# A change to a kernel

A Trainium2 kernel in raw Bass. Each change is traced through the code before it is run; then its result is given, and at the end why.

## The inputs

The reference program's inputs, by name, type and shape:

~~~text
L0_attn_a_x: float32 [1, 2048, 128]
L0_attn_a_Wq: float32 [128, 128]
L0_attn_a_Wk: float32 [128, 128]
L0_attn_a_Wv: float32 [128, 128]
L0_attn_a_Wbeta: float32 [128, 16]
L0_attn_a_Wg: float32 [128, 128]
L0_attn_a_Wout: float32 [128, 128]
L0_attn_a_ln_g: float32 [128]
L0_attn_a_ln_b: float32 [128]
L0_attn_b_W_qkv: float32 [384, 128]
L0_attn_b_proj: float32 [16, 8, 128]
L0_attn_b_W_out: float32 [128, 128]
L0_attn_b_b_out: float32 [128]
L0_ffn_w_g: float32 [128, 8]
L0_ffn_c_fc: float32 [8, 128, 512]
L0_ffn_c_proj: float32 [8, 512, 128]
~~~

## The kernel

This version passes the check below. Parts that the changes do not touch are left out, as marked.

~~~python
from contextlib import ExitStack
import concourse.bass as bass
from concourse import mybir
F32 = mybir.dt.float32
F32R = mybir.dt.float32r
BF16 = mybir.dt.bfloat16
I32 = mybir.dt.int32
ALU = mybir.AluOpType
ACT = mybir.ActivationFunctionType
AX_X = mybir.AxisListType.X
P = 128
TOK = 2048
D = 128
NT = TOK // P
H = 16
HD = D // H
EPS = 1e-5
BK = 512
NB = TOK // BK
TB = BK // P
QKVB = 3 * D + H
CH = 1024
NCH = TOK // CH
NSTEP = NCH * HD
ND = 4
NE = 8
FF = 4 * D
NF = FF // P
CAP = 640
NS = CAP // P
HALF = CAP // 2
KT = 2 * NT
ROW = D + 2
FAR = 65536.0
NG = 4
GH = H // NG
GR = GH * HD
STK = 3 * GR + 1
F = 128
PAIR = 2 * HD + 2
NK = 2 * NT
NQ = 8 * NB
N_SLOT = NQ + 3 * NB - 5
def unit_slot(c, u):
    return 8 * c + u + max(0, c - 1) + 2 * max(0, c - 2) + (u > 4) * (c >= 1) + ((u > 1) + (u > 3)) * (c >= 2)
UNIT_AT = {unit_slot(c, u): (c, u) for c in range(NB) for u in range(8)}
OUT_AT = {unit_slot(c + 1, 4) + 1: c for c in range(NB - 1)}
ROUTE_AT = {unit_slot(c + 2, 1) + 1: c for c in range(NB - 2)}
RANK_AT = {unit_slot(c + 2, 3) + 1: c for c in range(NB - 2)}
def program(nc, x, Wq, Wk, Wv, Wbeta, Wg, Wout, ln_g, ln_b, W_qkv, proj, W_out, b_out, w_g, c_fc, c_proj, out):
    ctx = ExitStack()
    def sb(name, shape, dt=F32, stack=None):
        return (stack or ctx).enter_context(nc.sbuf_tensor(name, shape, dt))
    def sem(name):
        return ctx.enter_context(nc.semaphore(name))
    with ctx:
        ps = ctx.enter_context(nc.psum_tensor("ps", [P, 8, BK], F32))
# ... lines 58 to 60 left out
        ident = sb("ident", [P, P])
        ones_bf = sb("ones_bf", [P, P], BF16)
        minus_bf = sb("minus_bf", [P, P], BF16)
        before_bf = sb("before_bf", [P, P], BF16)
        after_bf = sb("after_bf", [P, P], BF16)
        later_tile = sb("later_tile", [P, 2 * NE, TB])
        low_first = sb("low_first", [P, TB, NE])
        base_share = sb("base_share", [P, 4, NE], BF16)
        minus_one = sb("minus_one", [P, 1])
        eps_col = sb("eps_col", [P, 1])
        stats = sb("stats", [P, NT, 6])
        mv = sb("mv", [P, NT, 2])
        std = sb("std", [P, NT])
        rstd = sb("rstd", [P, NT])
        shift = sb("shift", [P, NT])
        wg_sb = sb("wg_sb", [P, NE])
        cproj_sb = sb("cproj_sb", [P, NE, NF, D])
        bout_all = sb("bout_all", [P, D])
        empty_rows = sb("empty_rows", [P, NS, ROW])
        wvT = sb("wvT", [P, D])
        wkT = sb("wkT", [P, D])
        wqT = sb("wqT", [P, D])
        woT = sb("woT", [P, D])
        slots_x = [nc.dram_tensor(f"slots_x{k}", [NE * CAP, ROW], F32).ap() for k in range(2)]
        chosen_y = [nc.dram_tensor(f"chosen_y{k}", [KT * P, D], F32).ap() for k in range(2)]
        with ExitStack() as a:
            wall = sb("wall", [P, QKVB], F32, a)
            wgate = sb("wgate", [P, D], F32, a)
            wout = sb("wout", [P, D], F32, a)
            lng = sb("lng", [P, 1], F32, a)
            lnb = sb("lnb", [P, 1], F32, a)
# ... lines 92 to 167 left out
        ln_stat, ln_mv, ln_std, ln_rstd, ln_shift, ln_out = (
            sem(n) for n in ("ln_stat", "ln_mv", "ln_std", "ln_rstd", "ln_shift", "ln_out"))
# ... lines 170 to 195 left out
        pstklo_ready = sem("pstklo_ready")
        mixed = sem("mixed")
        v2_mm, k2_mm, q2_mm, v2_ready = (sem(n) for n in ("v2_mm", "k2_mm", "q2_mm", "v2_ready"))
        khi2_ready, klo2_ready, qhi2_ready, qlo2_ready = (
            sem(n) for n in ("khi2_ready", "klo2_ready", "qhi2_ready", "qlo2_ready"))
        stk_in = [sem(f"stk_in{c}") for c in range(NB)]
        pstk_ready, stk_ones, aug_made, bias_added = (
            sem(n) for n in ("pstk_ready", "stk_ones", "aug_made", "bias_added"))
        f_mm, f_exp, f_ready, kv_mm = (sem(n) for n in ("f_mm", "f_exp", "f_ready", "kv_mm"))
        kv_copied, kv_turned, kvl_ready, at_mm, at_ready = (
            sem(n) for n in ("kv_copied", "kv_turned", "kvl_ready", "at_mm", "at_ready"))
        at_turned, den_ready, rden_ready, att_ready, att_turned, attT_ready, o2_mm, xres_b = (
            sem(n) for n in ("at_turned", "den_ready", "rden_ready", "att_ready", "att_turned",
                             "attT_ready", "o2_mm", "xres_b"))
        stored = sem("stored")
        N_CONST = 7
        block = ctx.enter_context(nc.Block())
        x_t = x.rearrange("a (t p) d -> p (a t) d", p=P)
        out_t = out.rearrange("a (t p) d -> p (a t) d", p=P)
        flat = lambda ap: ap.rearrange("p a b -> p (a b)")
        rooted = lambda n, c: {2: 2, 3: 2 + NB, 4: 2 + 2 * NB}[n] + c + 1
        pair_of = lambda n: slice(2 * ((NK + n) % 3), 2 * ((NK + n) % 3) + 2)
        def freed(n):
            if n < 0:
                return f_ready, NK + n + 1
            if n in UNIT_AT:
                c, u = UNIT_AT[n]
                return f_ready, NK + 8 * c + u + 1
            if n in OUT_AT:
                return xres_b, OUT_AT[n] + 1
            if n in ROUTE_AT:
                return logit_used, NB + ROUTE_AT[n] + 1
            return rank_used, NB + RANK_AT[n] + 1
        @block.sync
        def _(sp):
            for c in range(NB):
# ... lines 232 to 249 left out
            def clear_y(k, j):
                sp.dma_start(chosen_y[k][j * P:(j + 4) * P, :].rearrange("(j p) d -> p j d", p=P),
                             empty_rows[:, 0:4, 0:D]).then_inc(y_clear, 16)
            for j in range(0, KT, 4):
                clear_y(0, j)
            def experts(k):
                if k == 0:
                    sp.wait_ge(xres_a, NB)
                else:
                    for c in range(NB):
                        sp.wait_ge(stk_in[c], 2 * 16 * 3 * NG)
                sp.dma_start(cfc_sb[:], c_fc.rearrange("e d f -> d e f")).then_inc(cfc_in, 16)
                if k == 0:
                    for j in range(0, KT, 4):
                        clear_y(1, j)
                sp.wait_ge(scattered, 16 * KT * (k + 1))
                for e in range(NE):
                    b = e % 2
                    if e == 2 and k == 0:
                        sp.wait_ge(zeroed, 2)
                        for r in range(3):
                            for a_ in range(GH):
                                row = GR * r + HD * a_
                                sp.dma_start(projf[row:row + HD, :, a_ * F:(a_ + 1) * F],
                                             proj.rearrange("(g a) d f -> a d g f", a=GH)[a_]).then_inc(proj_in, 16)
                    if e >= 2:
                        sp.wait_ge(xe_turned, k * NE + e - 1)
                        sp.wait_ge(y_to_ready, k * NE + e - 1)
                    sp.dma_start(flat(xe[:, b, :, :]),
                                 slots_x[k][e * CAP:(e + 1) * CAP, :].rearrange("(p s) d -> p (s d)", s=NS)
                                 ).then_inc(xe_in[b], 16)
                for b in range(2):
                    sp.wait_ge(ye_out[b], 16 * NS * (NE // 2) * (k + 1))
                if k == 0:
                    sp.wait_ge(pstklo_ready, 1)
                for c in range(NB):
                    j = TB * c
                    sp.dma_start(got[:, j:j + TB, :],
                                 chosen_y[k][j * P:(j + TB) * P, :].rearrange("(j p) d -> p j d", p=P)
                                 ).then_inc(got_in[c], 16)
            experts(0)
            def stack(c, n):
                for g in range(NG):
                    for r, half in enumerate((0, 1, 0)):
                        sp.dma_start(stk[GR * r:GR * (r + 1), c, g, :].bitcast(F32),
                                     part[GR * g:GR * (g + 1), n, half, c * BK:(c + 1) * BK].bitcast(F32)
                                     ).then_inc(stk_in[c], 16)
# ... lines 297 to 311 left out
        def _(pool):
            pool.memset(empty_rows[:, :, 0:D], 0.0)
            pool.memset(empty_rows[:, :, D + 1:ROW], 0.0)
            pool.memset(empty_rows[:, :, D:D + 1].bitcast(I32), int(FAR)).then_inc(zeroed, 1)
            pool.memset(ident[:], 0.0)
            pool.memset(before_bf[:], -1.0)
# ... lines 318 to 355 left out
            def decay_product(n):
                pool.wait_ge(krep_out, n // 2 + 1)
                if n >= ND:
                    pool.wait_ge(scan_done, n - ND + 1)
                c = n // HD
                pool.tensor_tensor(decay[:, n % ND, :], krep_sb[:], bkT[:, c * CH:(c + 1) * CH],
                                   ALU.mult).then_inc(product_pool, 1)
            def read_product(n):
                c, i = divmod(n, HD)
                pool.wait_ge(scan_done, n + 1)
                if c:
                    pool.wait_ge(out_ready, (c - 1) * 2 + i // 4 + 1)
                pool.tensor_tensor(read[:, i, :], state[:, i, :], qT[:, c * CH:(c + 1) * CH],
                                   ALU.mult).then_inc(read_ready, 1)
            decay_product(1)
            for n in range(0, NSTEP, 2):
# ... lines 372 to 377 left out
            def experts(k):
                if k == 0:
                    pool.wait_ge(xres_a, 1)
                    pool.iota(rows_x[:, :, D].bitcast(I32), [[P, KT]], base=0,
                              channel_multiplier=1).then_inc(ids_made, 1)
                    pool.wait_ge(ids_made, 1)
                    pool.wait_ge(slots_clear, 16 * NE * 2)
                def scatter(kk, c):
                    for t in range(TB):
                        pool.indirect_dma_start(
                            out=slots_x[k], out_offset=bass.IndirectOffsetOnAxis(ap=put_at[:, c, kk, t:t + 1], axis=0),
                            in_=rows_x[:, kk * NT + c * TB + t, :], in_offset=None, bounds_check=NE * CAP - 1,
                            oob_is_err=False).then_inc(scattered, 16)
                for c in range(NB):
                    pool.wait_ge(index_ready, k * NB + c + 1)
                    pool.wait_ge(scattered, 16 * (k * KT + 2 * TB * c))
                    scatter(0, c)
                    pool.wait_ge(rows_made, k * NB + c + 1)
                    scatter(1, c)
                    if k == 0 and c == NB - 1:
                        pool.wait_ge(xres_a, NB)
                        pool.memset(projf[:], 0.0).then_inc(zeroed, 1)
                if k == 0:
                    pool.memset(kvl[:], 0.0)
                    for a_ in range(2):
                        pool.memset(vaug[:, :, :, (HD + 1) * a_ + HD:(HD + 1) * (a_ + 1)], 1.0)
                    pool.memset(vaug[:, :, :, PAIR:32], 0.0).then_inc(aug_made, 1)
                    pool.wait_ge(aug_made, 1)
                    pool.memset(pstk[3 * GR:STK, :, :].bitcast(F32), 1.0).then_inc(stk_ones, 1)
                    pool.wait_ge(stk_ones, 1)
                    pool.memset(stk[3 * GR:STK, :, :, :].bitcast(F32), 1.0).then_inc(stk_ones, 1)
                    pool.wait_ge(stk_ones, 2)
                pool.wait_ge(y_clear, 2 * 16 * KT // 4)
                for e in range(NE):
                    b = e % 2
                    s = k * NE + e
                    pool.wait_ge(y_to_ready, s + 1)
                    for i in range(NS):
                        if i in (0, 2):
                            pool.wait_ge(ye_ready, 2 * s + 1 + i // 2)
                        pool.indirect_dma_start(
                            out=chosen_y[k], out_offset=bass.IndirectOffsetOnAxis(ap=y_to[:, b, i:i + 1], axis=0),
                            in_=ye[:, b, i * D:(i + 1) * D], in_offset=None, bounds_check=KT * P - 1,
                            oob_is_err=False).then_inc(ye_out[b], 16)
            experts(0)
            pool.wait_ge(w_in, 16 * 10)
            for t in range(NT):
                pool.wait_ge(ln_out, 3 * NT + t + 1)
                ins = pool.tensor_tensor(xres[:, t, :], xres[:, t, :], bout_all[:], ALU.add)
                if t % TB == TB - 1:
                    ins.then_inc(bias_added, 1)
            experts(1)
        @block.scalar
        def _(act):
            copy = lambda o, i: act.activation(o, i, ACT.Copy)
            def layer_norm(n):
                act.wait_ge(ln_mv, NT * (n + 1))
                act.activation(std[:], mv[:, :, 1], ACT.Sqrt, bias=eps_col[:]).then_inc(ln_std, 1)
            def turned(n):
                for c in range(NB):
                    act.wait_ge(xn_turned, NB * n + c + 1)
                    copy(xnT[:, c * BK:(c + 1) * BK], ps[:, c, :]).then_inc(xnT_ready, 1)
            act.wait_ge(const_made, N_CONST)
            layer_norm(0)
            act.wait_ge(wT_mm, 1)
            for n, w in enumerate((wqT, wkT, wvT, woT)):
                copy(w[:], ps[:, 4, n * D:(n + 1) * D]).then_inc(wT_ready, 1)
# ... lines 445 to 461 left out
            def one_minus(n):
                if n % 2:
                    act.wait_ge(product_pool, n // 2 + 1)
                else:
                    act.wait_ge(krep_used, n + 2)
                act.activation(decay[:, n % ND, :], decay[:, n % ND, :], ACT.Identity, scale=-1.0,
                               bias=1.0).then_inc(decay_ready, 1)
            def krep_copy(n):
                act.wait_ge(krep_ready, n + 1)
                if n >= 2:
                    act.wait_ge(product_pool, n // 2)
                act.activation(krep_sb[:], flat(ps[:, 0:2, :]), ACT.Copy).then_inc(krep_out, 1)
            def oT_copy(c):
                act.wait_ge(out_ready, c * 2 + 2)
                copy(oT[:, c * CH:(c + 1) * CH], flat(ps[:, 6:8, :])).then_inc(oT_ready, 1)
            krep_copy(1)
            one_minus(0)
            for n in range(0, NSTEP, 2):
                one_minus(n + 1)
                if n + 2 < NSTEP:
                    one_minus(n + 2)
                    krep_copy(n + 3)
                if n >= HD and n % HD == 4:
                    oT_copy(n // HD - 1)
            oT_copy(NCH - 1)
# ... lines 487 to 489 left out
                act.activation(qT[:, c * BK:(c + 1) * BK], ps[:, 4 + c, :], ACT.Silu).then_inc(gate_ready, 1)
            for c in range(NB):
                act.wait_ge(o_turned, c + 1)
                copy(otok[:, TB * c:TB * c + TB, :].rearrange("p t (r m) -> p t r m", m=4),
                     ps[:, c, :].rearrange("p (t m r) -> p t r m", t=TB, m=4)).then_inc(otok_ready, 1)
            layer_norm(1)
            for c in range(NB):
                act.wait_ge(xn_turned, NB + c + 1)
                act.activation(bkT[:, c * BK:(c + 1) * BK], ps[:, c, :], ACT.Identity, scale=lng[:],
                               bias=lnb[:]).then_inc(nT_ready, 1)
            def ln_root(n, c):
                act.wait_ge(ln_mv, NT * n + TB * (c + 1))
                act.activation(std[:, TB * c:TB * c + TB], mv[:, TB * c:TB * c + TB, 1], ACT.Sqrt,
                               bias=eps_col[:]).then_inc(ln_std, 1)
            def ln_rows(n, c):
                act.wait_ge(ln_shift, (n // 2 - 1) * NB + c + 1)
                if n == 4 and c == 0:
                    act.wait_ge(scattered, 16 * KT)
                for t in range(TB * c, TB * c + TB):
                    act.activation(rows_x[:, t, 0:D], xres[:, t, :], ACT.Identity, scale=rstd[:, t:t + 1],
                                   bias=shift[:, t:t + 1]).then_inc(ln_out, 1)
            def second_rows(n, c):
                act.wait_ge(ln_out, NT * n + TB * (c + 1))
                copy(rows_x[:, NT + TB * c:NT + TB * c + TB, 0:D],
                     rows_x[:, TB * c:TB * c + TB, 0:D]).then_inc(rows_made, 1)
            def turned_rows(n, c, bank):
                act.wait_ge(xn_turned, NB * n + c + 1)
                copy(xnT[:, c * BK:(c + 1) * BK], ps[:, bank, :]).then_inc(xnT_ready, 1)
            def stack_proj():
                act.wait_ge(proj_in, 16 * 3 * GH)
                copy(flat(pstk[0:3 * GR, :, :]), flat(projf[:])).then_inc(pstk_ready, 1)
            def experts(k):
                for e in range(NE):
                    b = e % 2
                    s = k * NE + e
                    act.wait_ge(xe_in[b], 16 * (s // 2 + 1))
                    if s >= 2:
                        act.wait_ge(ye_ready, 2 * (s - 1))
                    act.activation(slot_w[:, b, :], xe[:, b, :, D + 1], ACT.Tanh, scale=0.5).then_inc(share_ready, 1)
                    if s == 2:
                        stack_proj()
                    for f in range(NF):
                        act.wait_ge(h_mm, s * NF + f + 1)
                        if f == 0 and s >= 2:
                            act.wait_ge(ye_mm, 2 * (s - 1))
                        act.activation(hT[:, b, f, :].rearrange("p (a n) -> p a n", a=2),
                                       ps[:, 2 + 2 * (f % 2):4 + 2 * (f % 2), 0:HALF],
                                       ACT.Gelu).then_inc(h_ready, 1)
                for b in range(2):
                    act.wait_ge(ye_out[b], 16 * NS * (NE // 2) * (k + 1))
                if k == 0:
                    act.wait_ge(pstklo_ready, 1)
                for c in range(NB):
                    j = NT + TB * c
                    act.dma_start(got[:, j:j + TB, :],
                                  chosen_y[k][j * P:(j + TB) * P, :].rearrange("(j p) d -> p j d", p=P)
                                  ).then_inc(got_in[c], 16)
# ... lines 547 to 568 left out
            def feature_exp(g, pair):
                act.wait_ge(f_mm, g + 1)
                if g >= 3:
                    act.wait_ge(f_ready, g - 2)
                act.activation(expo[:, g % 3, :], flat(ps[:, pair, :]), ACT.Exp,
                               bias=minus_one[:]).then_inc(f_exp, 1)
            def copy_at(c, gp):
                act.wait_ge(at_mm, 4 * c + 2 * gp + 2)
                if c >= 2:
                    act.wait_ge(at_turned, 2 * (c - 2) + gp + 1)
                copy(at_sb[:, c % 2, gp, :], ps[:, 6 + gp, :]).then_inc(at_ready, 1)
            def copy_attT(c, bank):
                act.wait_ge(att_turned, c + 1)
                if c:
                    act.wait_ge(o2_mm, c)
                copy(attT[:], ps[:, bank, :]).then_inc(attT_ready, 1)
            act.wait_ge(mixed, NB)
            for g in range(NK + 2):
                feature_exp(g, pair_of(g - NK))
            act.wait_ge(kv_mm, NK)
            copy(kv_sb[:], ps[:, 6:8, 0:2 * F]).then_inc(kv_copied, 1)
            for n in range(2, N_SLOT):
                if n in UNIT_AT:
                    c, u = UNIT_AT[n]
                    feature_exp(NK + 8 * c + u, pair_of(n))
                    if u == 2 and c:
                        copy_at(c - 1, 1)
                    if u == 5:
                        copy_at(c, 0)
                        if c:
                            ln_root(4, c - 1)
                    if u == 7 and c:
                        ln_rows(4, c - 1)
                elif n in OUT_AT:
                    copy_attT(OUT_AT[n], pair_of(n).start)
                elif n in ROUTE_AT:
                    turned_rows(4, ROUTE_AT[n], pair_of(n).start)
                    second_rows(4, ROUTE_AT[n])
            copy_at(NB - 1, 1)
            turned_rows(4, NB - 2, 0)
            second_rows(4, NB - 2)
            copy_attT(NB - 1, 2)
            ln_root(4, NB - 1)
            ln_rows(4, NB - 1)
            turned_rows(4, NB - 1, 0)
            second_rows(4, NB - 1)
            experts(1)
        @block.vector
        def _(dve):
            def layer_norm(n, src, dst):
                for t in range(NT):
                    if n == 0 and t % TB == 0:
                        dve.wait_ge(x_in[t // TB], 16)
                    if n == 1 and t % TB == 0:
                        dve.wait_ge(otok_ready, t // TB + 1)
                    dve.bn_stats(stats[:, t, :], src[:, t, :]).then_inc(ln_stat, 1)
                for t in range(NT):
                    dve.wait_ge(ln_stat, NT * n + t + 1)
                    dve.bn_aggr(mv[:, t, :], stats[:, t, :]).then_inc(ln_mv, 1)
                dve.wait_ge(ln_std, n + 1)
                dve.reciprocal(rstd[:], std[:]).then_inc(ln_rstd, 1)
                dve.wait_ge(ln_rstd, n + 1)
                for t in range(NT):
                    dve.tensor_scalar(dst[:, t, :], src[:, t, :], mv[:, t, 0:1], rstd[:, t:t + 1],
                                      ALU.subtract, ALU.mult).then_inc(ln_out, 1)
            layer_norm(0, xres, xn)
            dve.wait_ge(sel_made, 1)
# ... lines 636 to 641 left out
            for c in range(NB):
                tt = slice(TB * c, TB * c + TB)
                dve.wait_ge(norm_ready, c + 1)
                dve.tensor_scalar(rnorm[:, tt, :], rnorm[:, tt, :], 1e-12, None, ALU.max).then_inc(rn_clamped, 1)
                dve.wait_ge(rn_clamped, c + 1)
                dve.reciprocal(rnorm[:, tt, :], rnorm[:, tt, :]).then_inc(rn_ready, 1)
                dve.wait_ge(rn_ready, c + 1)
                qk = raw[:, tt, 0:2 * D].rearrange("p t (g d) -> p t g d", d=HD)
                dve.tensor_tensor(qk, qk, rnorm[:, tt, :].unsqueeze(3).broadcast_to((P, TB, 2 * H, HD)),
                                  ALU.mult).then_inc(unit_ready, 1)
            dve.wait_ge(beta_ready, 1)
            for c in range(NB):
                tt = slice(TB * c, TB * c + TB)
                dve.wait_ge(unit_ready, c + 1)
                dve.tensor_tensor(bk[:, tt, :].rearrange("p t (h d) -> p t h d", d=HD),
                                  raw[:, tt, D:2 * D].rearrange("p t (h d) -> p t h d", d=HD),
                                  beta[:, tt, :].unsqueeze(3).broadcast_to((P, TB, H, HD)),
                                  ALU.mult).then_inc(bk_ready, 1)
            for c in range(NB):
                cc = slice(c * BK, (c + 1) * BK)
# ... lines 662 to 668 left out
            def decay_product(n):
                c = n // HD
                dve.wait_ge(krep_ready, n + 1)
                if n >= ND:
                    dve.wait_ge(scan_done, n - ND + 1)
                dve.tensor_tensor(decay[:, n % ND, :], flat(ps[:, 0:2, :]), bkT[:, c * CH:(c + 1) * CH],
                                  ALU.mult).then_inc(krep_used, 2)
            def update(n):
                c = n // HD
                bank = flat(ps[:, 2 + 2 * (n % 2):4 + 2 * (n % 2), :])
                dve.wait_ge(vrep_ready, n + 1)
                dve.tensor_tensor(bank, bank, bkT[:, c * CH:(c + 1) * CH], ALU.mult).then_inc(update_ready, 1)
            def scan(n):
                i = n % HD
                dve.wait_ge(decay_ready, n + 1)
                dve.wait_ge(update_ready, n + 1)
                if n >= HD:
                    dve.wait_ge(read_ready, n - HD + 1)
                dve.tensor_tensor_scan(out=state[:, i, :], data0=decay[:, n % ND, :],
                                       data1=flat(ps[:, 2 + 2 * (n % 2):4 + 2 * (n % 2), :]),
                                       initial=state[:, i, CH - 1:CH], op0=ALU.mult,
                                       op1=ALU.add).then_inc(scan_done, 1)
            decay_product(0)
            for n in range(0, NSTEP, 2):
# ... lines 693 to 695 left out
                scan(n)
                update(n + 1)
                scan(n + 1)
            steps = [0]
            def link(ins):
                steps[0] += 1
                ins.then_inc(route_step, 1)
                dve.wait_ge(route_step, steps[0])
            def ln_stats(n, c):
                for t in range(TB * c, TB * c + TB):
                    dve.bn_stats(stats[:, t, :], xres[:, t, :]).then_inc(ln_stat, 1)
                for t in range(TB * c, TB * c + TB):
                    dve.wait_ge(ln_stat, NT * n + t + 1)
                    dve.bn_aggr(mv[:, t, :], stats[:, t, :]).then_inc(ln_mv, 1)
            def ln_scale(n, c):
                tt = slice(TB * c, TB * c + TB)
                dve.wait_ge(ln_std, rooted(n, c))
                dve.reciprocal(rstd[:, tt], std[:, tt]).then_inc(ln_rstd, 1)
                dve.wait_ge(ln_rstd, rooted(n, c))
                dve.scalar_tensor_tensor(out=shift[:, tt], in0=mv[:, tt, 0], scalar=-1.0, in1=rstd[:, tt],
                                         op0=ALU.mult, op1=ALU.mult).then_inc(ln_shift, 1)
            def choose(k, c, lg):
                wide = lambda ap: ap.unsqueeze(2).broadcast_to((P, TB, NE))
                by_tile = lambda kk: chosen[:, c, kk, :, :].rearrange("p e t -> p t e")
                dve.wait_ge(logit_mm, k * NB + c + 1)
                for kk, src in enumerate((lg, lg2[:])):
                    link(dve.tensor_reduce(top[:, kk, :], src, AX_X, ALU.max))
                    link(dve.tensor_tensor(ranked[:], src, wide(top[:, kk, :]), ALU.is_equal))
                    link(dve.tensor_tensor(ranked[:], ranked[:], low_first[:], ALU.mult))
                    link(dve.tensor_reduce(best[:, kk, :], ranked[:], AX_X, ALU.max))
                    link(dve.tensor_tensor(by_tile(kk), ranked[:], wide(best[:, kk, :]), ALU.is_equal))
                    if kk == 0:
                        dve.scalar_tensor_tensor(out=lg2[:], in0=by_tile(0), scalar=-1e30, in1=lg, op0=ALU.mult,
                                                 op1=ALU.add).then_inc(logit_used, 1)
                        dve.wait_ge(logit_used, k * NB + c + 1)
                dve.tensor_tensor_scan(out=upto[:, c % 2, :, :, :].rearrange("p k e t -> p (k e t)"),
                                       data0=flat(later_tile[:]),
                                       data1=chosen[:, c, :, :, :].rearrange("p k e t -> p (k e t)"),
                                       initial=0.0, op0=ALU.mult, op1=ALU.add).then_inc(chosen_ready, 1)
                for kk in range(2):
                    dve.tensor_tensor(rows_x[:, kk * NT + TB * c:kk * NT + TB * c + TB, D + 1], top[:, kk, :],
                                      top[:, 1 - kk, :], ALU.subtract)
            def begin_counts(k):
                dve.tensor_copy(carry[:], base_share[:]).then_inc(carry_ready, 1)
                dve.wait_ge(carry_ready, k * (NB + 1) + 1)
            def locate(k, c, ranks):
                dve.wait_ge(rank_mm, k * NB + c + 1)
                for kk in range(2):
                    ins = dve.tensor_tensor(
                        table[:, 2 * kk:2 * kk + 2, :, :], ranks[:, 2 * kk:2 * kk + 2, :, :],
                        chosen[:, c, kk, :, :].rearrange("p e t -> p t e").unsqueeze(1).broadcast_to((P, 2, TB, NE)),
                        ALU.mult)
                ins.then_inc(rank_used, 1)
                dve.wait_ge(rank_used, k * NB + c + 1)
                link(dve.tensor_reduce(place[:, c, :, :], table[:], AX_X, ALU.add))
                link(dve.tensor_scalar(dropped[:], place[:, c, 1:3, :], float(CAP), FAR, ALU.is_ge, ALU.mult))
                dve.tensor_tensor(put_at[:, c, :, :], place[:, c, 0:4:3, :], dropped[:],
                                  ALU.add).then_inc(index_ready, 1)
                upto_last = upto[:, c % 2, :, :, TB - 1]
                link(dve.tensor_tensor(carry[:, 0:3, :], carry[:, 0:3, :],
                                       upto_last[:, 0:1, :].broadcast_to((P, 3, NE)), ALU.add))
                dve.tensor_tensor(carry[:, 2, :], carry[:, 2, :], upto_last[:, 1, :], ALU.add)
                dve.tensor_tensor(carry[:, 3, :], carry[:, 3, :], upto_last[:, 1, :],
                                  ALU.subtract).then_inc(carry_ready, 1)
                dve.wait_ge(carry_ready, k * (NB + 1) + c + 2)
            layer_norm(1, otok, otok)
            for c in range(NB):
                cc = slice(c * BK, (c + 1) * BK)
                dve.wait_ge(nT_ready, c + 1)
                dve.wait_ge(gate_ready, c + 1)
                dve.tensor_tensor(gated[:, cc], bkT[:, cc], qT[:, cc], ALU.mult).then_inc(gated_ready, 1)
            def add_a(c):
                dve.wait_ge(y_mm, c + 1)
                rows = flat(xres[:, TB * c:TB * c + TB, :])
                dve.tensor_tensor(rows, ps[:, 4 + c, :], rows, ALU.add).then_inc(xres_a, 1)
                dve.wait_ge(xres_a, c + 1)
            begin_counts(0)
# ... lines 773 to 782 left out
            def experts(k):
                def turned_in(e):
                    b = e % 2
                    s = k * NE + e
                    dve.wait_ge(xe_turned, s + 1)
                    if s >= 2:
                        dve.wait_ge(h_mm, (s - 1) * NF)
                    dve.tensor_copy(xeT[:, b, :], flat(ps[:, 0:2, :])[:, 0:CAP]).then_inc(xeT_ready, 1)
                turned_in(0)
                for e in range(NE):
                    b = e % 2
                    s = k * NE + e
                    if e + 1 < NE:
                        turned_in(e + 1)
                    if s == 3:
                        dve.wait_ge(pstk_ready, 1)
                        low = slice(2 * GR, 3 * GR)
                        dve.tensor_tensor(flat(pstk[low, :, :]), flat(projf[low, :, :]), flat(pstk[low, :, :]).bitcast(F32),
                                              ALU.subtract).then_inc(pstklo_ready, 1)
                    if s >= 2:
                        dve.wait_ge(ye_out[b], 16 * NS * (s // 2))
                    dve.wait_ge(share_ready, s + 1)
                    dve.tensor_scalar(slot_w[:, b, :], slot_w[:, b, :], 0.5, 0.5, ALU.mult, ALU.add)
                    dve.wait_ge(xe_in[b], 16 * (s // 2 + 1))
                    dve.tensor_copy(y_to[:, b, :], xe[:, b, :, D].bitcast(I32)).then_inc(y_to_ready, 1)
                    dve.wait_ge(y_to_ready, s + 1)
                    for n, (i0, i1) in enumerate(((0, 2), (2, NS))):
                        dve.wait_ge(ye_mm, 2 * s + n + 1)
                        dve.tensor_tensor(ye[:, b, i0 * D:i1 * D].rearrange("p (i d) -> p i d", d=D),
                                          ps[:, 6 + n, 0:(i1 - i0) * D].rearrange("p (i d) -> p i d", d=D),
                                          slot_w[:, b, i0:i1].unsqueeze(2).broadcast_to((P, i1 - i0, D)),
                                          ALU.mult).then_inc(ye_ready, 1)
            def mix(k, c):
                dve.wait_ge(got_in[c], 32 * (k + 1))
                first = flat(got[:, TB * c:TB * c + TB, :])
                dve.tensor_tensor(first, first, flat(got[:, NT + TB * c:NT + TB * c + TB, :]),
                                  ALU.add).then_inc(mix_first, 1)
                dve.wait_ge(mix_first, k * NB + c + 1)
                rows = flat(xres[:, TB * c:TB * c + TB, :])
                dve.tensor_tensor(rows, rows, first, ALU.add).then_inc(mixed, 1)
            experts(0)
            def stats_chunk(c):
                dve.wait_ge(mixed, c + 1)
                for t in range(TB * c, TB * c + TB):
                    dve.bn_stats(stats[:, t, :], xres[:, t, :]).then_inc(ln_stat, 1)
                for t in range(TB * c, TB * c + TB):
                    dve.wait_ge(ln_stat, 3 * NT + t + 1)
                    dve.bn_aggr(mv[:, t, :], stats[:, t, :]).then_inc(ln_mv, 1)
            def norm_chunk(c):
                tt = slice(TB * c, TB * c + TB)
                dve.wait_ge(ln_std, rooted(3, c))
                dve.reciprocal(rstd[:, tt], std[:, tt]).then_inc(ln_rstd, 1)
                dve.wait_ge(ln_rstd, rooted(3, c))
                for t in range(TB * c, TB * c + TB):
                    dve.tensor_scalar(xn[:, t, :], xres[:, t, :], mv[:, t, 0:1], rstd[:, t:t + 1],
                                      ALU.subtract, ALU.mult).then_inc(ln_out, 1)
            def low_part(c, n, hi_ready, lo_ready):
                cc = slice(c * BK, (c + 1) * BK)
                dve.wait_ge(hi_ready, c + 1)
                dve.tensor_tensor(part[:, n, 1, cc], ps[:, 4 + 2 * n + c % 2, :], part[:, n, 0, cc].bitcast(F32),
                                  ALU.subtract).then_inc(lo_ready, 1)
# ... lines 844 to 856 left out
            def feature(g, pair):
                dve.wait_ge(f_exp, g + 1)
                if 4 <= g < NK + 4:
                    dve.wait_ge(kv_mm, g - 3)
                elif g >= NK + 4:
                    dve.wait_ge(at_mm, (g - NK - 4) // 2 + 1)
                dve.scalar_tensor_tensor(out=feat[:, g % 4, :], in0=expo[:, g % 3, :], scalar=1.0,
                                         in1=flat(ps[:, pair, :]), op0=ALU.min,
                                         op1=ALU.max).then_inc(f_ready, 1)
            def divide(c, gp):
                n = 2 * c + gp
                dve.wait_ge(at_turned, n + 1)
                if c >= 2:
                    dve.wait_ge(att_turned, c - 1)
                rows = ps[:, 6 + gp, :].rearrange("p (t r) -> p t r", r=32)
                pairs = rows[:, :, 0:PAIR].rearrange("p t (a e) -> p t a e", a=2)
                dve.tensor_scalar(den[:, gp, :, :], pairs[:, :, :, HD], 1e-8, None, ALU.add).then_inc(den_ready, 1)
                dve.wait_ge(den_ready, n + 1)
                dve.reciprocal(rden[:, gp, :, :], den[:, gp, :, :]).then_inc(rden_ready, 1)
                dve.wait_ge(rden_ready, n + 1)
                for a_ in range(2):
                    ins = dve.tensor_tensor(
                        att[:, c % 2, :, gp * 64:(gp + 1) * 64].rearrange("p t (g a d) -> p t g a d", a=2, d=HD)[:, :, :, a_, :],
                        rows.rearrange("p (t g) r -> p t g r", g=4)[:, :, :, 9 * a_:9 * a_ + HD],
                        rden[:, gp, :, a_].rearrange("p (t g) -> p t g", g=4).unsqueeze(3).broadcast_to((P, TB, 4, HD)),
                        ALU.mult)
                ins.then_inc(att_ready, 1)
            def add_b(c, bank):
                dve.wait_ge(o2_mm, c + 1)
                dve.wait_ge(bias_added, c + 1)
                rows = flat(xres[:, c * TB:(c + 1) * TB, :])
                dve.tensor_tensor(rows, ps[:, bank, :], rows, ALU.add).then_inc(xres_b, 1)
                dve.wait_ge(xres_b, c + 1)
            for g in range(NK + 2):
                feature(g, pair_of(g - NK))
            dve.wait_ge(kv_turned, 1)
            dve.wait_ge(aug_made, 1)
            heads = ps[:, 6, :].rearrange("p (q a g r) -> p q a g r", q=2, a=2, g=4)
            for a_ in range(2):
                cols = slice((HD + 1) * a_, (HD + 1) * (a_ + 1))
                dve.tensor_copy(kvl[:, :, a_, :, cols], heads[:, :, a_, :, cols]).then_inc(kvl_ready, 1)
            logits_in = lambda bank: ps[:, bank, 0:TB * NE].rearrange("p (t e) -> p t e", e=NE)
            ranks_in = lambda bank: ps[:, bank, P:2 * P].rearrange("p (r t e) -> p r t e", r=4, e=NE)
            begin_counts(1)
            for n in range(2, N_SLOT):
                if n in UNIT_AT:
                    c, u = UNIT_AT[n]
                    feature(NK + 8 * c + u, pair_of(n))
                    if u == 2 and c:
                        divide(c - 1, 1)
                    if u == 6 and c:
                        ln_scale(4, c - 1)
                    if u == 7:
                        divide(c, 0)
                elif n in OUT_AT:
                    add_b(OUT_AT[n], pair_of(n).start + 1)
                    ln_stats(4, OUT_AT[n])
                elif n in ROUTE_AT:
                    choose(1, ROUTE_AT[n], logits_in(pair_of(n).start + 1))
                elif n in RANK_AT:
                    locate(1, RANK_AT[n], ranks_in(pair_of(n).start))
            divide(NB - 1, 1)
            choose(1, NB - 2, logits_in(1))
            add_b(NB - 1, 3)
            ln_stats(4, NB - 1)
            locate(1, NB - 2, ranks_in(4))
            ln_scale(4, NB - 1)
            choose(1, NB - 1, logits_in(1))
            locate(1, NB - 1, ranks_in(4))
            experts(1)
            for c in range(NB):
                mix(1, c)
        @block.tensor
        def _(pe):
            def mm(o, lhsT, rhs, start=True, stop=True, **kw):
                return pe.matmul(o, lhsT, rhs, start=start, stop=stop, **kw)
            def turn(n, base):
                src = otok if n == 1 else xn
                for t in range(NT):
                    pe.wait_ge(ln_out, NT * base + t + 1)
                    ins = pe.transpose(ps[:, t // TB, (t % TB) * P:(t % TB + 1) * P], src[:, t, :], ident[:])
                    if t % TB == TB - 1:
                        ins.then_inc(xn_turned, 1)
# ... lines 940 to 967 left out
            def repeat(n, bank, hi, lo, done):
                c, i = divmod(n, HD)
                for h in range(2):
                    cols = slice(c * CH + h * BK, c * CH + (h + 1) * BK)
                    mm(ps[:, bank + h, :], sel[:, i, :], hi[:, cols], stop=False)
                    ins = mm(ps[:, bank + h, :], sel[:, i, :], lo[:, cols], start=False)
                ins.then_inc(done, 1)
            def repeat_k(n):
                if n % 2:
                    pe.wait_ge(krep_used, n + 1)
                elif n:
                    pe.wait_ge(krep_out, n // 2)
                repeat(n, 0, khi, klo, krep_ready)
            def repeat_v(n):
                if n >= 2:
                    pe.wait_ge(scan_done, n - 1)
                repeat(n, 2 + 2 * (n % 2), vhi, vlo, vrep_ready)
            def sum_rows(c, par):
                pe.wait_ge(read_ready, c * HD + 4 * par + 4)
                if par == 0 and c:
                    pe.wait_ge(oT_ready, c)
                for h in range(2):
                    for im in range(4):
                        ins = mm(ps[32 * im:32 * im + 32, 6 + h, :], headsum[:, par, :],
                                 read[:, 4 * par + im, h * BK:(h + 1) * BK], start=par == 0, stop=par == 1,
                                 tile_position=(0, 32 * im))
                ins.then_inc(out_ready, 1)
# ... lines 995 to 1027 left out
            def turn_rows(n, c, bank):
                for t in range(TB * c, TB * c + TB):
                    pe.wait_ge(ln_out, NT * n + t + 1)
                    ins = pe.transpose(ps[:, bank, (t % TB) * P:(t % TB + 1) * P], rows_x[:, t, 0:D], ident[:])
                ins.then_inc(xn_turned, 1)
            def logits(n, c, bank):
                pe.wait_ge(xnT_ready, NB * (n - 1) + c + 1)
                for t in range(TB * c, TB * c + TB):
                    ins = mm(ps[:, bank, (t % TB) * NE:(t % TB + 1) * NE], xnT[:, t * P:(t + 1) * P], wg_sb[:])
                ins.then_inc(logit_mm, 1)
# ... lines 1038 to 1052 left out
            def experts(k):
                pe.wait_ge(cproj_in, 16)
                pe.wait_ge(cfc_in, 16 * (k + 1))
                def turn_in(e):
                    b = e % 2
                    s = k * NE + e
                    pe.wait_ge(xe_in[b], 16 * (s // 2 + 1))
                    if s:
                        pe.wait_ge(xeT_ready, s)
                    for i in range(NS):
                        ins = pe.transpose(ps[:, i // TB, (i % TB) * P:(i % TB + 1) * P], xe[:, b, i, 0:D], ident[:])
                    ins.then_inc(xe_turned, 1)
                turn_in(0)
                for e in range(NE):
                    b = e % 2
                    s = k * NE + e
                    pe.wait_ge(xeT_ready, s + 1)
                    for f in range(NF):
                        if s * NF + f >= 2:
                            pe.wait_ge(h_ready, s * NF + f - 1)
                        for a_ in range(2):
                            ins = mm(ps[:, 2 + 2 * (f % 2) + a_, 0:HALF], cfc_sb[:, e, f * P:(f + 1) * P],
                                     xeT[:, b, a_ * HALF:(a_ + 1) * HALF])
                        ins.then_inc(h_mm, 1)
                    if e + 1 < NE:
                        turn_in(e + 1)
                    for n, (i0, i1) in enumerate(((0, 2), (2, NS))):
                        if s:
                            pe.wait_ge(ye_ready, 2 * s - 1 + n)
                        for i in range(i0, i1):
                            for f in range(NF):
                                if i == 0:
                                    pe.wait_ge(h_ready, s * NF + f + 1)
                                ins = mm(ps[:, 6 + n, (i - i0) * P:(i - i0 + 1) * P],
                                         hT[:, b, f, i * P:(i + 1) * P], cproj_sb[:, e, f, :],
                                         start=f == 0, stop=f == NF - 1)
                        ins.then_inc(ye_mm, 1)
# ... lines 1090 to 1097 left out
            def turn_chunk(c):
                if c >= 2:
                    pe.wait_ge(xnT_ready, 2 * NB + c - 1)
                for t in range(TB * c, TB * c + TB):
                    pe.wait_ge(ln_out, 3 * NT + t + 1)
                    ins = pe.transpose(ps[:, c % 2, (t % TB) * P:(t % TB + 1) * P], xn[:, t, :], ident[:])
                ins.then_inc(xn_turned, 1)
# ... lines 1105 to 1123 left out
            def key_features(s):
                t, gp = divmod(s, 2)
                c = t // TB
                pe.wait_ge(stk_in[c], 16 * 3 * NG)
                if s >= 3:
                    pe.wait_ge(f_ready, s - 2)
                for gm in range(2):
                    ins = mm(ps[:, 2 * (s % 3) + gm, :], stk[:, c, 2 * gp + gm, (t % TB) * P:(t % TB + 1) * P],
                             pstk[:, 2 * gp + gm, :])
                ins.then_inc(f_mm, 1)
            def two_heads(u):
                gp, j = divmod(u, 4)
                a_, half = divmod(j, 2)
                return [(gp, a_, 2 * half + x) for x in range(2)]
            def query_features(n):
                c, u = UNIT_AT[n]
                pe.wait_ge(stk_in[c], 2 * 16 * 3 * NG)
                for x, (gp, a_, cg) in enumerate(two_heads(u)):
                    g, w = divmod(8 * gp + 2 * cg + a_, GH)
                    ins = mm(ps[:, pair_of(n).start + x, :], pstk[:, g, w * F:(w + 1) * F], stk[:, c, g, :])
                ins.then_inc(f_mm, 1)
            def key_values(s):
                t, gp = divmod(s, 2)
                pe.wait_ge(f_ready, s + 1)
                for cg in range(4):
                    ins = mm(ps[32 * cg:32 * cg + 32, 6 + gp, 0:2 * F], vaug[:, t, 4 * gp + cg, :],
                             feat[:, s % 4, cg * 2 * F:(cg + 1) * 2 * F], start=t == 0, stop=t == NT - 1,
                             tile_position=(0, 32 * cg))
                ins.then_inc(kv_mm, 1)
# ... lines 1153 to 1175 left out
            def attend(v):
                c, u = divmod(v, 8)
                if u == 1 and c:
                    pe.wait_ge(att_ready, 2 * c - 1)
                if u == 5 and c:
                    pe.wait_ge(att_ready, 2 * c)
                for w in (v - 1, v):
                    for x, (gp, a_, cg) in enumerate(two_heads(w % 8)):
                        ins = mm(ps[32 * cg:32 * cg + 32, 6 + gp, :], kvl[:, gp, a_, cg, :],
                                 feat[:, (NK + w) % 4, x * BK:(x + 1) * BK], start=a_ == 0, stop=a_ == 1,
                                 tile_position=(0, 32 * cg))
                ins.then_inc(at_mm, 1)
            def turn_at(c, gp):
                pe.wait_ge(at_ready, 2 * c + gp + 1)
                for t in range(TB):
                    ins = pe.transpose(ps[:, 6 + gp, t * P:(t + 1) * P], at_sb[:, c % 2, gp, t * P:(t + 1) * P], ident[:])
                ins.then_inc(at_turned, 1)
            def turn_att(c, bank):
                pe.wait_ge(att_ready, 2 * c + 2)
                for t in range(TB):
                    ins = pe.transpose(ps[:, bank, t * P:(t + 1) * P], att[:, c % 2, t, :], ident[:])
                ins.then_inc(att_turned, 1)
            def out_b(c, bank):
                pe.wait_ge(attT_ready, c + 1)
                for t in range(TB):
                    ins = mm(ps[:, bank, t * P:(t + 1) * P], attT[:, t * P:(t + 1) * P], woT[:])
                ins.then_inc(o2_mm, 1)
# ... lines 1203 to 1243 left out
_INS = ["L0_attn_a_x", "L0_attn_a_Wq", "L0_attn_a_Wk", "L0_attn_a_Wv", "L0_attn_a_Wbeta", "L0_attn_a_Wg",
        "L0_attn_a_Wout", "L0_attn_a_ln_g", "L0_attn_a_ln_b", "L0_attn_b_W_qkv", "L0_attn_b_proj",
        "L0_attn_b_W_out", "L0_attn_b_b_out", "L0_ffn_w_g", "L0_ffn_c_fc", "L0_ffn_c_proj"]
def kernel(**inputs):
# ... lines 1248 to 1252 left out
    for name in _INS:
        a = np.ascontiguousarray(inputs[name])
        arrays["in_" + name] = a
        args.append(nc.dram_tensor("in_" + name, a.shape, mybir.dt.from_np(a.dtype), kind="ExternalInput").ap())
    out = nc.dram_tensor("out_0", (1, TOK, D), F32, kind="ExternalOutput").ap()
# ... lines 1258 to 1261 left out
~~~

## The check

Each version is built for the chip and then run in the instruction-level simulator with its race detector on. The run must end, and the outputs must be finite and agree with the reference within bounds. A version can fail by a data race, a semaphore race, a deadlock, NaN or inf, wrong values, a read of memory that it has not written, or a refusal by the build. The simulator fills memory that was never written with NaN and refuses most reads of bytes that still belong to an earlier tile.

## Change 1, to the kernel above

~~~diff
--- before.py
+++ after.py
@@ -73,6 +73,10 @@
         std = sb("std", [P, NT])
         rstd = sb("rstd", [P, NT])
         shift = sb("shift", [P, NT])
+        var_eps = sb("var_eps", [P, TB])
+        guess = sb("guess", [P, TB])
+        y_sq = sb("y_sq", [P, TB])
+        half = sb("half", [P, TB])
         wg_sb = sb("wg_sb", [P, NE])
         cproj_sb = sb("cproj_sb", [P, NE, NF, D])
         bout_all = sb("bout_all", [P, D])
@@ -208,12 +212,13 @@
             sem(n) for n in ("at_turned", "den_ready", "rden_ready", "att_ready", "att_turned",
                              "attT_ready", "o2_mm", "xres_b"))
         stored = sem("stored")
+        root_step, root_ready = sem("root_step"), sem("root_ready")
         N_CONST = 7
         block = ctx.enter_context(nc.Block())
         x_t = x.rearrange("a (t p) d -> p (a t) d", p=P)
         out_t = out.rearrange("a (t p) d -> p (a t) d", p=P)
         flat = lambda ap: ap.rearrange("p a b -> p (a b)")
-        rooted = lambda n, c: {2: 2, 3: 2 + NB, 4: 2 + 2 * NB}[n] + c + 1
+        rooted = lambda n, c: {2: 2, 3: 2 + NB, 4: 3 + NB}[n] + c + 1
         pair_of = lambda n: slice(2 * ((NK + n) % 3), 2 * ((NK + n) % 3) + 2)
         def freed(n):
             if n < 0:
@@ -392,6 +397,8 @@
                     pool.wait_ge(index_ready, k * NB + c + 1)
                     pool.wait_ge(scattered, 16 * (k * KT + 2 * TB * c))
                     scatter(0, c)
+                    if k == 1 and c + 1 < NB - 1:
+                        inverse_root(c + 1)
                     pool.wait_ge(rows_made, k * NB + c + 1)
                     scatter(1, c)
                     if k == 0 and c == NB - 1:
@@ -419,6 +426,27 @@
                             out=chosen_y[k], out_offset=bass.IndirectOffsetOnAxis(ap=y_to[:, b, i:i + 1], axis=0),
                             in_=ye[:, b, i * D:(i + 1) * D], in_offset=None, bounds_check=KT * P - 1,
                             oob_is_err=False).then_inc(ye_out[b], 16)
+            root_steps = [0]
+            def link_root(ins):
+                root_steps[0] += 1
+                ins.then_inc(root_step, 1)
+                pool.wait_ge(root_step, root_steps[0])
+            def inverse_root(c):
+                tt = slice(TB * c, TB * c + TB)
+                pool.wait_ge(ln_mv, NT * 4 + TB * (c + 1))
+                link_root(pool.tensor_scalar(var_eps[:], mv[:, tt, 1], EPS, None, ALU.add))
+                link_root(pool.tensor_scalar(guess[:].bitcast(I32), var_eps[:].bitcast(I32), -0.5, float(0x5F3759DF),
+                                             ALU.mult, ALU.add))
+                link_root(pool.tensor_scalar(half[:], var_eps[:], 0.5, None, ALU.mult))
+                y = guess[:]
+                for it in range(3):
+                    new = rstd[:, tt] if it == 2 else guess[:]
+                    link_root(pool.tensor_tensor(y_sq[:], y, y, ALU.mult))
+                    link_root(pool.tensor_tensor(y_sq[:], y_sq[:], half[:], ALU.mult))
+                    link_root(pool.tensor_scalar(y_sq[:], y_sq[:], -1.0, 1.5, ALU.mult, ALU.add))
+                    link_root(pool.tensor_tensor(new, y_sq[:], y, ALU.mult))
+                link_root(pool.tensor_scalar(half[:], mv[:, tt, 0], -1.0, None, ALU.mult))
+                pool.tensor_tensor(shift[:, tt], half[:], rstd[:, tt], ALU.mult).then_inc(root_ready, 1)
             experts(0)
             pool.wait_ge(w_in, 16 * 10)
             for t in range(NT):
@@ -426,6 +454,7 @@
                 ins = pool.tensor_tensor(xres[:, t, :], xres[:, t, :], bout_all[:], ALU.add)
                 if t % TB == TB - 1:
                     ins.then_inc(bias_added, 1)
+            inverse_root(0)
             experts(1)
         @block.scalar
         def _(act):
@@ -502,7 +531,10 @@
                 act.activation(std[:, TB * c:TB * c + TB], mv[:, TB * c:TB * c + TB, 1], ACT.Sqrt,
                                bias=eps_col[:]).then_inc(ln_std, 1)
             def ln_rows(n, c):
-                act.wait_ge(ln_shift, (n // 2 - 1) * NB + c + 1)
+                if n == 4 and c < NB - 1:
+                    act.wait_ge(root_ready, c + 1)
+                else:
+                    act.wait_ge(ln_shift, {2: c, 4: NB}[n] + 1)
                 if n == 4 and c == 0:
                     act.wait_ge(scattered, 16 * KT)
                 for t in range(TB * c, TB * c + TB):
@@ -595,8 +627,6 @@
                         copy_at(c - 1, 1)
                     if u == 5:
                         copy_at(c, 0)
-                        if c:
-                            ln_root(4, c - 1)
                     if u == 7 and c:
                         ln_rows(4, c - 1)
                 elif n in OUT_AT:
@@ -708,7 +738,7 @@
                     dve.wait_ge(ln_stat, NT * n + t + 1)
                     dve.bn_aggr(mv[:, t, :], stats[:, t, :]).then_inc(ln_mv, 1)
             def ln_scale(n, c):
-                tt = slice(TB * c, TB * c + TB)
+                tt = slice(TB * c, TB * c + TB) if n == 2 else slice(NT - TB, NT)
                 dve.wait_ge(ln_std, rooted(n, c))
                 dve.reciprocal(rstd[:, tt], std[:, tt]).then_inc(ln_rstd, 1)
                 dve.wait_ge(ln_rstd, rooted(n, c))
@@ -904,8 +934,6 @@
                     feature(NK + 8 * c + u, pair_of(n))
                     if u == 2 and c:
                         divide(c - 1, 1)
-                    if u == 6 and c:
-                        ln_scale(4, c - 1)
                     if u == 7:
                         divide(c, 0)
                 elif n in OUT_AT:
@@ -920,7 +948,7 @@
             add_b(NB - 1, 3)
             ln_stats(4, NB - 1)
             locate(1, NB - 2, ranks_in(4))
-            ln_scale(4, NB - 1)
+            ln_scale(4, 0)
             choose(1, NB - 1, logits_in(1))
             locate(1, NB - 1, ranks_in(4))
             experts(1)
~~~

### Trace

1. The diff, hunk by hunk.
   - Four SBUF scratch tiles `var_eps`, `guess`, `y_sq`, `half`, each [128, 4] F32.
   - Two semaphores, `root_step` and `root_ready`. The `rooted` base for n=4 goes from 2+2*NB to 3+NB.
   - Pool `experts(1)`: `inverse_root(c + 1)` after `scatter(0, c)` for c=0 and 1.
   - Pool: definitions of `link_root` and `inverse_root`, which read `mv` and write `rstd` and `shift`.
   - Pool: `inverse_root(0)` before `experts(1)`.
   - `ln_rows`: n=4, c<3 waits on `root_ready`; otherwise it waits on `ln_shift` at {2: c, 4: NB}+1.
   - ACT loop: `ln_root(4, c-1)` removed.
   - `ln_scale`: for n=4 the slice is 12:16.
   - DVE loop: `ln_scale(4, c-1)` removed.
   - DVE tail: `ln_scale(4, 0)` replaces `ln_scale(4, NB - 1)`.

2. Scratch tiles. Each adds 16 bytes of data per partition, so growth is small. `var_eps` is written before `guess` and `half` read it. `guess` is written before the first square, `y_sq` by the square. No byte is read before its write.

3. Operands on Pool. All are in SBUF: `mv`, `rstd`, `shift` and scratch, and no PSUM is touched. The magic step reads the I32 bits as a number, multiplies by -0.5 and adds 0x5F3759DF in fp32. Rounding at about 1.6e9 costs on the order of 64 units of the pattern, which is a tiny relative change in the guess. Three Newton trips y(1.5 - 0.5*v*y*y) absorb it. The third writes `rstd[:, tt]`. Then shift = -mean*rstd, as `ln_scale` computed. The values for c=0..2 hold.

4. Ordering inside `inverse_root`. Every operation but the last has `link_root`, whose count rises by one and is waited on at once. The last reads `half` and `rstd` after linked writes and raises `root_ready`. In the next call `half` is rewritten only at its third operation, after two completed links. So that rewrite follows the read.

5. Can Pool and the rest block each other? `ln_mv` stands at 64 before n=4. `inverse_root(0)` waits for 68, raised by `ln_stats(4, 0)` at slot `unit_slot(1,4)+1`. ACT needs `root_ready` 1 at unit (1,7). Pool's preceding work is the bias adds, which wait on `ln_out` up to 64 from `norm_chunk`. That closes.

6. `inverse_root(1)` stands behind `index_ready` 5, given by `locate(1, 0)` at `unit_slot(2,3)+1` = 22+1 = 23 (16+3+1+1+1 = 22). It then waits for `ln_mv` 72 from `ln_stats(4, 1)` at `unit_slot(2,4)+1` = 24 (16+4+1+0+2 = 23, plus 1). ACT needs it at unit (2,7), later. `scatter(0, 0)` needs `scattered` 512, from phase 0. `inverse_root(2)` stands behind `rows_made` 5 (from slot `unit_slot(2,1)+1`) and `index_ready` 6 from `locate(1, 1)` at `unit_slot(3,3)+1`. It waits for `ln_mv` 76 from the OUT slot after unit (3,4), and ACT needs it at unit (3,7). No printed wait forms a cycle.

7. `ln_rows` counts. `ln_shift` gets 4 increments from n=2, which the old n=4 wait NB+c+1 confirms. The one n=4 `ln_scale` makes it 5, and the wait for c=3 is `{4: NB}` + 1 = 5. For n=2 it stays c+1. For c=0..2 `root_ready` gives 1, 2, 3. ACT reads `rstd` and `shift` columns 0:12 after those.

8. Pool's writes to old `rstd` columns: could DVE's `norm_chunk` still read them? Pool has waited for `ln_out` 64, the last increment of `norm_chunk(3)`, which closes that. The n=4 `ln_scale` now touches only 12:16, disjoint from Pool's 0:12.

9. Counts of `ln_std`. Two whole-tensor layer norms give 2. `rooted(2, c)` runs 3..6 and `rooted(3, c)` 7..10. The old `rooted(4, c)` ran 11..14, with the four `ln_root(4, c)` calls printed, so the passing version must stand at 10 or more before n=4. Now a single `ln_root(4, 3)` takes it to 11. The new wait is `rooted(4, 0)` = 3 + 4 + 0 + 1 = 8.

10. Does `dve.wait_ge(ln_std, 8)` still order the reciprocal after ACT's Sqrt? The value 8 is passed in n=3, at the second chunk, and DVE itself has already waited for 10 in `norm_chunk(3)`. So the wait is empty. `dve.reciprocal(rstd[:, 12:16], std[:, 12:16])` may run while or before ACT's `ln_root(4, 3)` writes `std[:, 12:16]`.

11. Another path that orders them? `ln_root(4, 3)` waits `ln_mv` 80, given by DVE's `ln_stats(4, 3)`, which orders it only after that. Its own increment is `ln_std`, and only DVE waits on that. ACT's next step is `ln_rows(4, 3)`, which waits `ln_shift` 5, produced after the reciprocal. So no later ACT signal can reach DVE first. Between them DVE has `locate(1, 2)` with `rank_mm` 7. The PE rank lines are left out, but nothing ACT issues after `ln_root(4, 3)` can precede the reciprocal. No edge exists.

12. The same number serves `ln_rstd`. Before n=4 it stands at 10, so `dve.wait_ge(ln_rstd, 8)` is empty too. `scalar_tensor_tensor` then reads `rstd[:, 12:16]` right behind the reciprocal that writes it. The Trainium skill's VectorE page (VectorE: DVE Perf Modes) says the DRAIN does not make a same-engine read after write safe without a semaphore or an intervening operation. This is a second unordered pair. ACT's later read of `rstd` is behind `ln_shift` only.

13. Weighing. Pool's new work, the slot order and the `ln_shift` counts hold. The threshold 8 where 11 is needed leaves two unordered pairs: ACT's write of `std[:, 12:16]` against DVE's read, and DVE's write of `rstd[:, 12:16]` against its next read. Both are met on every schedule, before any output is compared. Stale `std` could give wrong values in the last block, but the race detector should speak first. The forecast is a data race on `std`, or on `rstd` just after it.

Verdict before the run: it fails with a data race (chance of passing: 3 in 100).

### Result

The version failed with a data race.

~~~text
RaceCondition: Single-core race (core 0)
READ(std) without proper synchronization with prior op WRITE(std) which is Activation instruction #278, but this READ is only synchronized with Activation instructions through #277.
Prior Instruction I-1700 : ACT Activation wait:S[ln_mv]>=80 out=[dt.float32@std_set+12:[[16, 128], [1, 4]]] in=[dt.float32@mv_set+25:[[32, 128], [2, 4]], dt.float32@eps_col_set:[[1, 128], [1, 1]], 1, 0] func=ActivationFunctionType.Sqrt  update:S[ln_std]++1
Current Instruction I-3031 : DVE Reciprocal wait:S[ln_std]>=8 out=[dt.float32@rstd_set+12:[[16, 128], [1, 4]]] in=[dt.float32@std_set+12:[[16, 128], [1, 4]]]  update:S[ln_rstd]++1
~~~

## Trying a fix

Steps 9, 10 and 12 found it: I-3031 waits for `ln_std` 8, but I-1700's Sqrt raises it from 10 to 11. The `rooted` base for n=4 must again be `2 + 2 * NB`, giving 11; that one edit also mends the `ln_rstd` wait.

~~~diff
--- before.py
+++ after.py
@@ -219,5 +219,5 @@
         out_t = out.rearrange("a (t p) d -> p (a t) d", p=P)
         flat = lambda ap: ap.rearrange("p a b -> p (a b)")
-        rooted = lambda n, c: {2: 2, 3: 2 + NB, 4: 3 + NB}[n] + c + 1
+        rooted = lambda n, c: {2: 2, 3: 2 + NB, 4: 2 + 2 * NB}[n] + c + 1
         pair_of = lambda n: slice(2 * ((NK + n) % 3), 2 * ((NK + n) % 3) + 2)
         def freed(n):
~~~

With 10 counts before n=4, `rooted(4, 0)` becomes 11, so the reciprocal waits for the last Sqrt and `scalar_tensor_tensor` waits for the reciprocal. Each semaphore gets exactly one more increment, so neither wait can starve. No storage is added. The remaining risk is a fault in Pool's `inverse_root` that the race hid, such as the integer guess or the unlinked reuse of `half`; its waits and arithmetic trace cleanly, so a pass is likely. Chance of passing: 88 in 100.

The patched version passed the check.

The run confirms the one-line patch: it cures the fault, adds only the two missing orders, and keeps the rest of the change. The patched version was not run on a chip. It gives up no overlap that the data allowed, and no other printed place shows the slip. The run does not separate the `ln_std` wait from the `ln_rstd` wait, both moved by one line. The count of 10 before n=4 leans on left-out n=2 and n=3 calls.

## Why change 1 failed

The code sets the rule: a count wait orders a read only if its threshold cannot be reached without the write that is read. Before the change, `rooted(4, c)` ran 11 to 14, one value for each `ln_root(4, c)`, so both waits in `ln_scale` held.

A chip could be harmed too: the engines synchronize only through semaphores, so the reciprocal may read old `std` (not run).

The trace in hindsight. The forecast was right. Steps 9, 10 and 12 decided it. Step 6 has one slip: "`unit_slot(2,3)+1` = 22+1 = 23 (16+3+1+1+1 = 22)". For c=2, u=3 the terms are 16 + 3 + 1 + 0 + 0 + 1 = 21, so `locate(1, 0)` runs at slot 22. Its conclusion stands, since slot 24 for `ln_stats(4, 1)` is right and still later. Step 12's second pair on `rstd` is not named by the message; the patched version lacks it. Step 9 leaned on left-out n=2 and n=3 calls, whose counts follow from the thresholds. The patched version settles for the simulator the doubts on Pool's arithmetic, slot order and `ln_shift` counts.

To carry over. When a change removes some increments of a running semaphore, recount the total before and after the remaining producer, and check that every wait sharing the threshold formula, here `ln_std` and `ln_rstd`, demands a value that cannot be reached without the write that it guards, unless another path orders the pair.
